# A change to a kernel

A Trainium2 kernel in Tile. Each change is traced through the code before it is run; then its result is given, and at the end why.

## The inputs

From the reference program:

~~~python
kernel_name = 'mk_adaln_d1_jaxref_r4_1ace7e'
~~~

The reference program's inputs, by name, type and shape:

~~~text
L0_attn_hidden_states: float32 [4, 512, 1024]
L0_attn_in_proj_w: float32 [1024, 4096]
L0_attn_conv_w: float32 [2048, 4]
L0_attn_conv_b: float32 [2048]
L0_attn_x_proj_w: float32 [96, 2048]
L0_attn_dt_proj_w: float32 [2048, 64]
L0_attn_dt_bias: float32 [2048]
L0_attn_A_log: float32 [2048, 16]
L0_attn_D_param: float32 [2048]
L0_attn_out_proj_w: float32 [1024, 2048]
L0_attn_dt_ln_w: float32 [64]
L0_attn_B_ln_w: float32 [16]
L0_attn_C_ln_w: float32 [16]
L0_ffn_W_res: float32 [16, 1024]
L0_ffn_W_pre: float32 [4, 1024]
L0_ffn_W_post: float32 [4, 1024]
L0_ffn_H_res_base: float32 [4, 4]
L0_ffn_H_pre_base: float32 [4]
L0_ffn_H_post_base: float32 [4]
L0_ffn_gate: float32 [1]
L0_ffn_W_branch: float32 [256, 256]
L0_c: float32 [4, 1024]
L0_wmod: float32 [1024, 6144]
~~~

## The kernel

This version passes the check below. Parts that the changes do not touch are left out, as marked.

~~~python
from contextlib import ExitStack
import concourse.bass as bass
import concourse.tile as tile
from concourse import mybir
from concourse.masks import make_identity
from concourse._compat import with_exitstack
F32 = mybir.dt.float32
AF = mybir.ActivationFunctionType
ALU = mybir.AluOpType
AX = mybir.AxisListType
PSUM = bass.MemoryType.PSUM
DRAM = bass.MemoryType.DRAM
P = 128
B, T, H = 4, 512, 1024
DIN, N, R, KC = 2048, 16, 64, 4
TB = 256
NH = T // TB
NBLK = B * NH
TT = TB // P
# ... lines 20 to 27 stand in the diff
NTT = B * T // P
SINKHORN_ITERS = 50
INV_TAU = 10.0
EPS_RMS = 1e-06
EPS_LN = 1e-05
EPS_FFN = 1.1920929e-07
SA, CA, GA, SB, CB, GB = range(6)
@with_exitstack
def adaln_block(
    ctx: ExitStack,
    tc: tile.TileContext,
    x: bass.AP,
    c_t: bass.AP,
    wmod: bass.AP,
    in_w: bass.AP,
    out_w: bass.AP,
    xproj_w: bass.AP,
    dtproj_w: bass.AP,
    conv_w: bass.AP,
    conv_b: bass.AP,
    dt_bias: bass.AP,
    d_param: bass.AP,
    a_log: bass.AP,
    ln_w: bass.AP,
    w24: bass.AP,
    base24: bass.AP,
    gate: bass.AP,
    w_branch: bass.AP,
    out: bass.AP,
):
# ... lines 58 to 64 stand in the diff
    make_identity(nc, ident)
    nhalf = const.tile([P, 8], F32, name="nhalf")
    pool.memset(nhalf, -0.5)
    mod_t = const.tile([P, 6, HC, B], F32, name="mod_t")
    x1_dram = [dram.tile([TB, H], F32, name=f"x1_{k}", tag=f"x1_{k}") for k in range(NBLK)]
    def rsqrt(dst, src):
        pool.tensor_tensor(dst, src, nhalf[:, : src.shape[1]], ALU.pow)
    def layernorm_stats(pl, xt, n, name):
        st = pl.tile([P, n, 2, 6], F32, name=f"st_{name}", tag="ln_st")
        mv = pl.tile([P, n, 2], F32, name=f"mv_{name}", tag="ln_mv")
        ve = pl.tile([P, n], F32, name=f"ve_{name}", tag="ln_ve")
        for t in range(n):
            for s in range(2):
                vec.bn_stats(st[:, t, s, :], xt[:, t, s * 512 : (s + 1) * 512])
            vec.bn_aggr(mv[:, t, :], st[:, t, :, :])
        vec.tensor_scalar(ve, mv[:, :, 1], EPS_LN, None, ALU.add)
        rs = pl.tile([P, n], F32, name=f"rs_{name}", tag="ln_rs")
        rsqrt(rs, ve)
        return mv, rs
# ... lines 84 to 93 stand in the diff
        load(ct, c_t)
        sc = p1.tile([P, HC, B], F32, name="sc")
        act.activation(sc, ct, AF.Exp, scale=-1.0)
        vec.tensor_scalar(sc, sc, 1.0, None, ALU.add)
# ... lines 98 to 104 stand in the diff
                for j in range(2):
                    for k in range(HC):
                        pe.matmul(
                            pm[:, 2 * q + j, :],
                            w[:, k, j * P : (j + 1) * P],
                            sc[:, k, :],
                            start=(k == 0),
                            stop=(k == HC - 1),
                        )
            m = mod_t[:, kind]
            if kind in (CA, CB):
                vec.tensor_scalar(m, pm, 1.0, None, ALU.add)
            elif kind in (GA, GB):
                sg = p1.tile([P, HC, B], F32, name=f"sg_{kind}", tag="sg")
                vec.tensor_copy(m, pm)
                vec.tensor_scalar(sg, m, 0.0, 2.0, ALU.is_ge, ALU.mult)
                ab = p1.tile([P, HC, B], F32, name=f"ab_{kind}", tag="ab")
                vec.tensor_scalar(ab, m, -1.0, 0.25, ALU.mult, ALU.max)
                vec.tensor_tensor(ab, ab, m, ALU.max)
                vec.scalar_tensor_tensor(m, sg, -1.0, ab, ALU.add, ALU.mult)
            else:
                vec.tensor_copy(m, pm)
        xpw = p1.tile([P, DC, E], F32, name="xpw")
        dtw = p1.tile([R, DIN], F32, name="dtw")
        cw = p1.tile([P, DC, KC], F32, name="cw")
        cb = p1.tile([P, DC], F32, name="cb")
        dtb = p1.tile([P, DC], F32, name="dtb")
# ... lines 132 to 139 stand in the diff
            load(xpw, xproj_w)
            load(lnw, ln_w.partition_broadcast(P))
            load(dtw, dtproj_w)
            load(dtb, dt_bias)
            load(dpar, d_param)
# ... lines 145 to 239 stand in the diff
            rs = p1.tile([P, TT, 3], F32, name=f"rs_{k}", tag="rs")
            vec.tensor_reduce(rs[:, :, 0:1], sq[:, :, :R], AX.X, ALU.add)
            vec.tensor_reduce(
                rs[:, :, 1:3], sq[:, :, R:].rearrange("p t (s n) -> p t s n", n=N), AX.X, ALU.add
            )
            vec.tensor_scalar(rs[:, :, 0:1], rs[:, :, 0:1], 1.0 / R, EPS_RMS, ALU.mult, ALU.add)
            vec.tensor_scalar(rs[:, :, 1:3], rs[:, :, 1:3], 1.0 / N, EPS_RMS, ALU.mult, ALU.add)
            rr = p1.tile([P, TT, 3], F32, name=f"rr_{k}", tag="rr")
            rsqrt(rr.rearrange("p t s -> p (t s)"), rs.rearrange("p t s -> p (t s)"))
            vec.tensor_tensor(
                ss[:, :, :R], ss[:, :, :R], rr[:, :, 0:1].to_broadcast([P, TT, R]), ALU.mult
            )
            for s in range(2):
                seg = ss[:, :, R + s * N : R + (s + 1) * N]
                vec.tensor_tensor(
# ... lines 255 to 394 stand in the diff
        ps_bc = ph.enter_context(tc.tile_pool(name="ps_bc", bufs=2, space=PSUM))
        ps_tr = ph.enter_context(tc.tile_pool(name="ps_ft", bufs=4, space=PSUM))
        ps_lg = ph.enter_context(tc.tile_pool(name="ps_lg", bufs=2, space=PSUM))
        w24_sb = p1.tile([P, HC, NL], F32, name="w24_sb")
        load(w24_sb, w24)
        base = p1.tile([P, NL], F32, name="base")
        load(base, base24.partition_broadcast(P))
        wbr = p1.tile([P, C // P, C], F32, name="wbr")
        load(wbr, w_branch)
        gt = p1.tile([P, 1], F32, name="gt")
        load(gt, gate.partition_broadcast(P))
        gm = p1.tile([P, 1], F32, name="gm")
        act.activation(gt, gt, AF.Exp, scale=-1.0)
        vec.tensor_scalar(gt, gt, 1.0, None, ALU.add)
        vec.reciprocal(gt, gt)
        vec.tensor_scalar(gm, gt, -1.0, 1.0, ALU.mult, ALU.add)
        ones = p1.tile([P, P], F32, name="ones")
        pool.memset(ones, 1.0)
        x1 = p1.tile([P, NTT, H], F32, name="x1")
        h2 = p1.tile([P, NTT, H], F32, name="h2")
        lg = p1.tile([P, NTT, NL], F32, name="lg")
        rows = {}
        def mod_rows(b, kind):
            t = p1.tile([P, H], F32, name=f"row_{b}_{kind}", tag=f"row_{kind}")
            rows[b, kind] = t
            for q in range(2):
                pb = ps_bc.tile([P, 4, P], F32, name=f"pb_{b}_{kind}_{q}", tag="bc")
                for i in range(4):
                    dg = p2.tile([P, P], F32, name=f"dg_{b}_{kind}_{q}_{i}", tag="dg")
                    vec.tensor_scalar(
                        dg, ident, mod_t[:, kind, 4 * q + i, b : b + 1], None, ALU.mult
                    )
                    pe.matmul(pb[:, i, :], ones, dg, start=True, stop=True)
                act.copy(t[:, q * 512 : (q + 1) * 512], pb.rearrange("p i c -> p (i c)"))
        def front(i):
            b, r = divmod(i, T // P)
            src = x1_dram[i // TT]
            load(x1[:, i, :], src[(i % TT) * P : (i % TT + 1) * P, :])
            mv, rs = layernorm_stats(p2, x1[:, i : i + 1, :], 1, f"f{i}")
            hh = h2[:, i, :]
            vec.tensor_scalar(hh, x1[:, i, :], mv[:, 0, 0:1], rs, ALU.subtract, ALU.mult)
            vec.tensor_tensor(hh, hh, rows[b, CB], ALU.mult)
            pool.tensor_tensor(hh, hh, rows[b, SB], ALU.add)
            junk = p1.tile([P, H], F32, name=f"junk_{i}", tag="junk")
            ms = p2.tile([P, 1], F32, name=f"ms_{i}", tag="ms")
            act.activation(junk, hh, AF.Square, accum_out=ms)
            vec.tensor_scalar(ms, ms, 1.0 / H, EPS_FFN, ALU.mult, ALU.add)
            r2 = p2.tile([P, 1], F32, name=f"r2_{i}", tag="r2")
            rsqrt(r2, ms)
            ht = p2.tile([P, HC, P], F32, name=f"hft_{i}", tag="hft")
            for q in range(2):
                pt = ps_tr.tile([P, 4, P], F32, name=f"pft_{i}_{q}", tag="tr")
                for j in range(4):
                    h0 = (4 * q + j) * P
                    pe.transpose(pt[:, j, :], hh[:, h0 : h0 + P], ident)
                act.copy(ht[:, 4 * q : 4 * q + 4, :], pt)
            pl = ps_lg.tile([P, NL], F32, name=f"plg_{i}", tag="lg")
            for j in range(HC):
                pe.matmul(pl, ht[:, j, :], w24_sb[:, j, :], start=(j == 0), stop=(j == HC - 1))
            vec.scalar_tensor_tensor(lg[:, i, :], pl, r2, base, ALU.mult, ALU.add)
        HT = NTT // 2
        hres = p1.tile([P, NTT, NS, NS], F32, name="hres")
        hpp = p1.tile([P, NTT, 2, NS], F32, name="hpp")
        def sinkhorn(hf):
            ts_ = slice(hf * HT, (hf + 1) * HT)
            sh = [P, HT, NS, NS]
            def small(name):
                return p1.tile([P, HT, NS], F32, name=f"{name}_{hf}")
            z = p1.tile(sh, F32, name=f"z_{hf}")
            w = p1.tile(sh, F32, name=f"zw_{hf}")
            nu, nv, mx, sm = small("nu"), small("nv"), small("mx"), small("sm")
            vec.tensor_scalar(
                z, lg[:, ts_, : NS * NS].rearrange("p t (i j) -> p t i j", j=NS), INV_TAU, None,
                ALU.mult,
            )
            pool.memset(nv, 0.0)
            def over_i(v):
                return v.unsqueeze(2).to_broadcast(sh)
            def over_j(v):
                return v.unsqueeze(3).to_broadcast(sh)
            def half_step(new, old, along_old, along_new, view):
                vec.tensor_tensor(w, z, along_old(old), ALU.subtract)
                vec.tensor_reduce(mx, view(w), AX.X, ALU.max)
                vec.tensor_tensor(w, w, along_new(mx), ALU.subtract)
                act.activation(w, w, AF.Exp)
                vec.tensor_reduce(sm, view(w), AX.X, ALU.add)
                act.activation(sm, sm, AF.Ln)
                vec.tensor_tensor(new, mx, sm, ALU.add)
                yield
            for _ in range(SINKHORN_ITERS):
                yield from half_step(nu, nv, over_i, over_j, lambda a: a)
                yield from half_step(
# ... lines 487 to 489 left out
            vec.tensor_tensor(w, z, over_j(nu), ALU.subtract)
            vec.tensor_tensor(w, w, over_i(nv), ALU.subtract)
            act.activation(w, w, AF.Exp)
            vec.tensor_scalar(hr, w, gt, None, ALU.mult)
            dg = hr.rearrange("p t i j -> p t (i j)")[:, :, 0 : NS * NS : NS + 1]
            vec.tensor_scalar(dg, dg, gm, None, ALU.add)
        def softmaxes(hf):
            ts_ = slice(hf * HT, (hf + 1) * HT)
# ... lines 498 to 500 left out
            src = lg[:, ts_, NS * NS :].rearrange("p t (s n) -> p t s n", n=NS)
            vec.tensor_reduce(s, src, AX.X, ALU.max)
            vec.tensor_tensor(v, src, s.unsqueeze(3).to_broadcast(sh), ALU.subtract)
            act.activation(v, v, AF.Exp)
            vec.tensor_reduce(s, v, AX.X, ALU.add)
            vec.reciprocal(s, s)
            vec.tensor_tensor(v, v, s.unsqueeze(3).to_broadcast(sh), ALU.mult)
        ybr = {}
        def branch(i):
            hs = [h2[:, i, n * C : (n + 1) * C] for n in range(NS)]
            xp = p2.tile([P, C], F32, name=f"xpre_{i}", tag="xpre")
            act.activation(xp, hs[0], AF.Copy, scale=hpp[:, i, 0, 0:1])
            for n in range(1, NS):
                vec.scalar_tensor_tensor(xp, hs[n], hpp[:, i, 0, n : n + 1], xp, ALU.mult, ALU.add)
            pt = ps_tr.tile([P, C // P, P], F32, name=f"pxt_{i}", tag="tr")
            for j in range(C // P):
                pe.transpose(pt[:, j, :], xp[:, j * P : (j + 1) * P], ident)
            xt = p2.tile([P, C // P, P], F32, name=f"xpt_{i}", tag="xpt")
            act.copy(xt, pt)
            py = ps_tr.tile([P, C], F32, name=f"pyb_{i}", tag="tr")
            for j in range(C // P):
                pe.matmul(py, xt[:, j, :], wbr[:, j, :], start=(j == 0), stop=(j == C // P - 1))
            yb = p1.tile([P, C], F32, name=f"yb_{i}", tag="yb", bufs=HT)
            act.copy(yb, py)
            ybr[i] = yb
        def mix(i):
            b = i // (T // P)
            hs = [h2[:, i, n * C : (n + 1) * C] for n in range(NS)]
            o = p2.tile([P, NS, C], F32, name=f"o_{i}", tag="o")
            for n in range(NS):
                act.activation(o[:, n, :], ybr[i], AF.Copy, scale=hpp[:, i, 1, n : n + 1])
                for m in range(NS):
                    vec.scalar_tensor_tensor(
                        o[:, n, :], hs[m], hres[:, i, n, m : m + 1], o[:, n, :], ALU.mult, ALU.add
                    )
            of = o.rearrange("p n c -> p (n c)")
            pool.tensor_tensor(of, of, rows[b, GB], ALU.mult)
            vec.tensor_tensor(of, of, x1[:, i, :], ALU.add)
            r = i % (T // P)
            load(out[b, r * P : (r + 1) * P, :], of)
        for hf in range(2):
            for i in range(hf * HT, (hf + 1) * HT):
                if i % (T // P) == 0:
                    for kind in (CB, SB):
                        mod_rows(i // (T // P), kind)
# ... lines 546 to 548 left out
        while runs:
            for g in list(runs):
                if next(g, runs) is runs:
                    runs.remove(g)
        for i in range(NTT):
            if i % (T // P) == 0:
                mod_rows(i // (T // P), GB)
            branch(i)
            mix(i)
def kernel(**inputs):
# ... lines 559 to 562 left out
    at = {k[len("L0_attn_"):]: v for k, v in a.items() if k.startswith("L0_attn_")}
# ... lines 564 to 566 left out
    arrays = {
        "x": at["hidden_states"],
        "c_t": chunks(a["L0_c"].T),
        "wmod": a["L0_wmod"].reshape(HC, P, 6 * H // TB, TB).transpose(2, 1, 0, 3),
        "in_w": at["in_proj_w"].reshape(HC, P, 2 * NP, TB).transpose(2, 1, 0, 3),
        "out_w": at["out_proj_w"].reshape(HC, P, DC, P).transpose(0, 3, 2, 1),
# ... lines 573 to 589 left out
    args = [
        nc.dram_tensor(k, v.shape, mybir.dt.from_np(v.dtype), kind="ExternalInput").ap()
        for k, v in arrays.items()
    ]
    args.append(nc.dram_tensor("out_dram", (B, T, H), F32, kind="ExternalOutput").ap())
# ... lines 595 to 598 left out
~~~

## The check

Each version is built for the chip and then run in the instruction-level simulator with its race detector on. The run must end, and the outputs must be finite and agree with the reference within bounds. A version can fail by a data race, a semaphore race, a deadlock, NaN or inf, wrong values, a read of memory that it has not written, or a refusal by the build. The simulator fills memory that was never written with NaN and refuses most reads of bytes that still belong to an earlier tile. Tile gives a tile its slot at its first write; tiles of one tag take their slots in the order in which the code first writes them, while other ready work may be reordered; a deadlock over slots is found when the kernel is built.

## Change 1, to the kernel above

~~~diff
--- before.py
+++ after.py
@@ -20,8 +20,10 @@
 HC = H // P
 DC = DIN // P
 NP = DC // 2
-G = 4
-NG = N // G
+PAD = KC - 1
+QC = 4
+NQ = DC // QC
+GB_ = 4
 E = R + 2 * N
 NS, C = 4, 256
 NL = NS * NS + 2 * NS
@@ -58,7 +60,7 @@
     nc = tc.nc
     vec, act, pool, pe = nc.vector, nc.scalar, nc.gpsimd, nc.tensor
     load = nc.sync.dma_start
-    act.preload_act_table_set("natural_log_exp_and_others")
+    act.preload_act_table_set("exp_and_others")
     const = ctx.enter_context(tc.tile_pool(name="const", bufs=1))
     dram = ctx.enter_context(tc.tile_pool(name="dram", bufs=1, space=DRAM))
     ident = const.tile([P, P], F32, name="ident")
@@ -84,10 +86,9 @@
     with ExitStack() as ph:
         p1 = ph.enter_context(tc.tile_pool(name="p1", bufs=1))
         p2 = ph.enter_context(tc.tile_pool(name="p2", bufs=2))
-        ps_mm = ph.enter_context(tc.tile_pool(name="ps_mm", bufs=3, space=PSUM))
-        ps_da = ph.enter_context(tc.tile_pool(name="ps_da", bufs=3, space=PSUM))
-        ps_y = ph.enter_context(tc.tile_pool(name="ps_y", bufs=1, space=PSUM))
-        ps_tr = ph.enter_context(tc.tile_pool(name="ps_tr", bufs=1, space=PSUM))
+        ps_ht = ph.enter_context(tc.tile_pool(name="ps_ht", bufs=2, space=PSUM))
+        ps_da = ph.enter_context(tc.tile_pool(name="ps_da", bufs=2, space=PSUM))
+        ps_mm = ph.enter_context(tc.tile_pool(name="ps_mm", bufs=2, space=PSUM))
         def wtile(name):
             return p1.tile([P, HC, TB], F32, name=name, tag="wts", bufs=3)
         ct = p1.tile([P, HC, B], F32, name="ct")
@@ -98,7 +99,7 @@
         vec.reciprocal(sc, sc)
         vec.tensor_tensor(sc, sc, ct, ALU.mult)
         def modulation(kind):
-            pm = ps_tr.tile([P, HC, B], F32, name=f"pm_{kind}", tag="tr")
+            pm = ps_mm.tile([P, HC, B], F32, name=f"pm_{kind}", tag="mm")
             for q in range(4):
                 w = wtile(f"wm_{kind}_{q}")
                 load(w, wmod[kind * 4 + q])
@@ -132,8 +133,7 @@
         dpar = p1.tile([P, DC], F32, name="dpar")
         aneg = p1.tile([P, DC, N], F32, name="aneg")
         lnw = p1.tile([P, E], F32, name="lnw")
-        hist = p1.tile([P, DC, KC - 1], F32, name="hist")
-        state = p1.tile([P, DC, N], F32, name="state")
+        state = p1.tile([P, N, DC], F32, name="state")
         def load_constants():
             load(cw, conv_w)
             load(cb, conv_b)
@@ -145,95 +145,113 @@
             load(aneg, a_log)
             act.activation(aneg, aneg, AF.Exp)
             vec.tensor_scalar(aneg, aneg, -1.0, None, ALU.mult)
-        def log_sigmoid_exp(t, src):
-            act.activation(t, src, AF.Abs)
-            act.activation(t, t, AF.Exp, scale=-1.0)
-            act.activation(t, t, AF.Ln, bias=1.0)
-            vec.scalar_tensor_tensor(t, src, 0.0, t, ALU.min, ALU.subtract)
-            act.activation(t, t, AF.Exp)
-        xts, hts, xcs, bcs, dtrs = {}, {}, {}, {}, {}
+        def quad_tile(name, tag, bufs):
+            return p1.tile([P, QC, TB], F32, name=name, tag=tag, bufs=bufs)
+        def scratch(name):
+            return quad_tile(name, "tmp", 2)
+        hts, xcs, bts, cts, ets, szs, dts, us, accs, ys = ({} for _ in range(10))
         def stage_norm(k):
             b, half = divmod(k, NH)
-            xt = p1.tile([P, TT, H], F32, name=f"xt_{k}", tag="xt", bufs=2)
-            xts[k] = xt
+            xt = p1.tile([P, TT, H], F32, name=f"xt_{k}", tag="xt")
             load(xt, x[b, half * TB : (half + 1) * TB, :].rearrange("(t p) h -> p t h", p=P))
             mv, rs = layernorm_stats(p2, xt, TT, f"a{k}")
-            xn = p1.tile([P, TT, H], F32, name=f"xn_{k}", tag="xn")
+            nm = p2.tile([P, TT], F32, name=f"nm_{k}", tag="nm")
+            vec.scalar_tensor_tensor(nm, mv[:, :, 0], -1.0, rs, ALU.mult, ALU.mult)
             for t in range(TT):
-                vec.tensor_scalar(
-                    xn[:, t, :], xt[:, t, :], mv[:, t, 0:1], rs[:, t : t + 1],
-                    ALU.subtract, ALU.mult,
+                act.activation(
+                    xt[:, t, :], xt[:, t, :], AF.Identity,
+                    bias=nm[:, t : t + 1], scale=rs[:, t : t + 1],
                 )
-            ht = p2.tile([P, HC, TB], F32, name=f"ht_{k}", tag="ht")
+            ht = p2.tile([P, HC, PAD + TB], F32, name=f"ht_{k}", tag="ht")
             hts[k] = ht
+            if half == 0:
+                pool.memset(ht[:, :, :PAD], 0.0)
+            else:
+                pool.tensor_copy(ht[:, :, :PAD], hts[k - 1][:, :, TB:])
             for q in range(HC // 2):
-                pt = ps_tr.tile([P, 2, TB], F32, name=f"pt_{k}_{q}", tag="tr")
+                pt = ps_mm.tile([P, 2, TB], F32, name=f"pt_{k}_{q}", tag="mm")
                 for j in range(2):
                     for t in range(TT):
                         h0 = (2 * q + j) * P
                         pe.transpose(
-                            pt[:, j, t * P : (t + 1) * P], xn[:, t, h0 : h0 + P], ident
+                            pt[:, j, t * P : (t + 1) * P], xt[:, t, h0 : h0 + P], ident
                         )
                 for j in range(2):
                     i = 2 * q + j
                     act.activation(
-                        ht[:, i, :], pt[:, j, :], AF.Identity,
+                        ht[:, i, PAD:], pt[:, j, :], AF.Identity,
                         bias=mod_t[:, SA, i, b : b + 1], scale=mod_t[:, CA, i, b : b + 1],
                     )
-        def project(k, p, what):
-            w = wtile(f"wi_{what}_{k}_{p}")
+                yield 256
+        def stage_x(k, p):
+            w = wtile(f"wx_{k}_{p}")
             load(w, in_w[p])
-            pp = ps_mm.tile([P, 2, TB], F32, name=f"pp_{what}_{k}_{p}", tag="mm")
-            for j in range(2):
-                for i in range(HC):
-                    pe.matmul(
-                        pp[:, j, :],
-                        w[:, i, j * P : (j + 1) * P],
-                        hts[k][:, i, :],
-                        start=(i == 0),
-                        stop=(i == HC - 1),
-                    )
-            return pp
-        def stage_x(k, p):
-            half = k % NH
-            pp = project(k, p, "x")
-            cs = slice(2 * p, 2 * p + 2)
-            xp = p2.tile([P, 2, TB + KC - 1], F32, name=f"xp_{k}_{p}", tag="xp")
-            if half == 0:
-                pool.memset(xp[:, :, : KC - 1], 0.0)
-            else:
-                pool.tensor_copy(xp[:, :, : KC - 1], hist[:, cs, :])
-            act.copy(xp[:, :, KC - 1 :], pp)
-            if half < NH - 1:
-                pool.tensor_copy(hist[:, cs, :], xp[:, :, TB:])
-            xc = p1.tile([P, 2, TB], F32, name=f"xc_{k}_{p}", tag="xc", bufs=18)
-            xcs[k, p] = xc
+            q = p // 2
+            if p % 2 == 0:
+                xcs[k, q] = quad_tile(f"xc_{k}_{q}", "xc", 6)
+            xc = xcs[k, q]
             for j in range(2):
                 i = 2 * p + j
+                c = i % QC
+                pp = ps_mm.tile([P, PAD + TB], F32, name=f"pp_{k}_{i}", tag="mm")
+                for h in range(HC):
+                    pe.matmul(
+                        pp, w[:, h, j * P : (j + 1) * P], hts[k][:, h, :],
+                        start=(h == 0), stop=(h == HC - 1),
+                    )
+                    if h % 2:
+                        yield 2 * TB
                 act.activation(
-                    xc[:, j, :], pp[:, j, :], AF.Identity,
+                    xc[:, c, :], pp[:, PAD:], AF.Identity,
                     bias=cb[:, i : i + 1], scale=cw[:, i, KC - 1 : KC],
                 )
                 for tap in range(KC - 1):
                     vec.scalar_tensor_tensor(
-                        xc[:, j, :], xp[:, j, tap : tap + TB], cw[:, i, tap : tap + 1],
-                        xc[:, j, :], ALU.mult, ALU.add,
-                    )
-            sg = p1.tile([P, 2, TB], F32, name=f"sx_{k}_{p}", tag="sg_x")
-            log_sigmoid_exp(sg, xc)
-            vec.tensor_tensor(xc, xc, sg, ALU.mult)
+                        xc[:, c, :], pp[:, tap : tap + TB], cw[:, i, tap : tap + 1], xc[:, c, :],
+                        ALU.mult, ALU.add,
+                    )
+            if p % 2:
+                sg = scratch(f"sx_{k}_{q}")
+                act.activation(sg, xc, AF.Tanh, scale=0.5)
+                act.activation(sg, sg, AF.Copy, scale=0.5, bias=0.5)
+                pool.tensor_tensor(xc, xc, sg, ALU.mult)
+        def stage_z(k, q):
+            sz = p1.tile([P, TT, 2, 2 * P], F32, name=f"sz_{k}_{q}", tag="sz", bufs=2)
+            sg = scratch(f"sgz_{k}_{q}").rearrange("p a b -> p (a b)").rearrange(
+                "p (t s c) -> p t s c", t=TT, s=2
+            )
+            for s in range(2):
+                p = 2 * q + s
+                w = wtile(f"wz_{k}_{p}")
+                load(w, in_w[NP + p])
+                pz = ps_mm.tile([P, TT, 2 * P], F32, name=f"pz_{k}_{p}", tag="mm")
+                for t in range(TT):
+                    for h in range(HC):
+                        pe.matmul(
+                            pz[:, t, :], hts[k][:, h, PAD + t * P : PAD + (t + 1) * P], w[:, h, :],
+                            start=(h == 0), stop=(h == HC - 1),
+                        )
+                        if h % 2:
+                            yield 2 * TB
+                act.activation(sg[:, :, s, :], pz, AF.Tanh, scale=0.5)
+                act.copy(sz[:, :, s, :], pz)
+            act.activation(sg, sg, AF.Copy, scale=0.5, bias=0.5)
+            pool.tensor_tensor(sz, sz, sg, ALU.mult)
+            szs[k, q] = sz
         def stage_bc(k):
-            px = ps_tr.tile([P, TT, E], F32, name=f"px_{k}", tag="tr")
+            px = ps_mm.tile([P, TT, E], F32, name=f"px_{k}", tag="mm")
             for t in range(TT):
                 for i in range(DC):
                     pe.matmul(
                         px[:, t, :],
-                        xcs[k, i // 2][:, i % 2, t * P : (t + 1) * P],
+                        xcs[k, i // QC][:, i % QC, t * P : (t + 1) * P],
                         xpw[:, i, :],
                         start=(i == 0),
                         stop=(i == DC - 1),
                     )
-            ss = p1.tile([P, TT, E], F32, name=f"ss_{k}", tag="ss")
+                    if i % 4 == 3:
+                        yield 512
+            ss = p2.tile([P, TT, E], F32, name=f"ss_{k}", tag="ss")
             sq = p1.tile([P, TT, E], F32, name=f"sq_{k}", tag="sq")
             act.copy(ss, px)
             act.activation(sq, ss, AF.Square)
@@ -255,140 +273,222 @@
                     seg, seg, rr[:, :, s + 1 : s + 2].to_broadcast([P, TT, N]), ALU.mult
                 )
             vec.tensor_tensor(ss, ss, lnw.unsqueeze(1).to_broadcast([P, TT, E]), ALU.mult)
-            pt = ps_tr.tile([E, TB], F32, name=f"pe_{k}", tag="tr")
+            pt = ps_mm.tile([E, TB], F32, name=f"pe_{k}", tag="mm")
             for t in range(TT):
                 pe.transpose(pt[:, t * P : (t + 1) * P], ss[:, t, :], ident)
             et = p2.tile([E, TB], F32, name=f"et_{k}", tag="et")
-            dtrs[k] = et
+            ets[k] = et
             act.copy(et, pt)
-            bcd = dram.tile([2 * N, TB], F32, name=f"bcd_{k}", tag=f"bcd_{k}")
-            load(bcd, et[R:E, :])
-            got = []
+            bcd = dram.tile([N, TB], F32, name=f"bcd_{k}", tag=f"bcd_{k}")
+            load(bcd, et[R : R + N, :])
+            bts[k] = bcd
+            cts[k] = ss[:, :, R + N :]
+            yield 256
+        def load_b(k, q, g):
+            t = p1.tile([P, GB_, TB], F32, name=f"b_{k}_{q}_{g}", tag="b", bufs=4)
+            load(t, bts[k][g * GB_ : (g + 1) * GB_, :].partition_broadcast(P))
+            return t
+        def stage_dt(k, q):
+            dv = quad_tile(f"dv_{k}_{q}", "dv", 2)
+            dts[k, q] = dv
             for s in range(2):
-                for g in range(NG):
-                    t = p1.tile([P, G, TB], F32, name=f"bc_{k}_{s}_{g}", tag=f"bc_{s}_{g}")
-                    n0 = s * N + g * G
-                    load(t, bcd[n0 : n0 + G, :].partition_broadcast(P))
-                    got.append(t)
-            bcs[k] = got
-        def stage_scan(k, p):
+                pd = ps_mm.tile([P, 2, TB], F32, name=f"pd_{k}_{q}_{s}", tag="mm")
+                for j in range(2):
+                    i = QC * q + 2 * s + j
+                    pe.matmul(
+                        pd[:, j, :], dtw[:, i * P : (i + 1) * P], ets[k][:R, :],
+                        start=True, stop=True,
+                    )
+                for j in range(2):
+                    i = QC * q + 2 * s + j
+                    act.activation(
+                        dv[:, 2 * s + j, :], pd[:, j, :], AF.Softplus, bias=dtb[:, i : i + 1]
+                    )
+            xc = xcs[k, q]
+            u = quad_tile(f"u_{k}_{q}", "u", 2)
+            us[k, q] = u
+            pool.tensor_tensor(u, dv, xc, ALU.mult)
+            xd = scratch(f"xd_{k}_{q}")
+            for c in range(QC):
+                i = QC * q + c
+                act.activation(xd[:, c, :], xc[:, c, :], AF.Copy, scale=dpar[:, i : i + 1])
+            acc = p1.tile([P, TT, QC * P], F32, name=f"acc_{k}_{q}", tag="acc", bufs=2)
+            accs[k, q] = acc
+            for t in range(TT):
+                pa = ps_mm.tile([P, QC * P], F32, name=f"pa_{k}_{q}_{t}", tag="mm")
+                for c in range(QC):
+                    pe.transpose(
+                        pa[:, c * P : (c + 1) * P], xd[:, c, t * P : (t + 1) * P], ident
+                    )
+                act.copy(acc[:, t, :], pa)
+        def stage_out(k, i):
+            b, half = divmod(k, NH)
+            q = i // 2
+            if i % 2 == 0:
+                ao = p1.tile([P, 2, TB], F32, name=f"ao_{k}_{q}", tag="ao")
+                stage_out.ao = ao
+            ao = stage_out.ao
+            w = p1.tile([P, DC, P], F32, name=f"wo_{k}_{i}", tag="wts", bufs=3)
+            load(w, out_w[i])
+            po = ps_mm.tile([P, TB], F32, name=f"po_{k}_{i}", tag="mm")
+            for d in range(DC):
+                pe.matmul(
+                    po, w[:, d, :], ys[k, d // QC][:, d % QC, :],
+                    start=(d == 0), stop=(d == DC - 1),
+                )
+                if d % 2:
+                    yield 2 * TB
+            act.activation(
+                ao[:, i % 2, :], po, AF.Copy, scale=mod_t[:, GA, i, b : b + 1]
+            )
+            if i % 2:
+                hs = slice(q * 2 * P, (q + 1) * 2 * P)
+                xr = p2.tile([P, TT, 2 * P], F32, name=f"xr_{k}_{q}", tag="xr")
+                load(
+                    xr,
+                    x[b, half * TB : (half + 1) * TB, hs].rearrange("(t p) h -> p t h", p=P),
+                )
+                pt = ps_mm.tile([P, TT, 2, P], F32, name=f"pr_{k}_{q}", tag="mm")
+                for t in range(TT):
+                    for j in range(2):
+                        pe.transpose(pt[:, t, j, :], ao[:, j, t * P : (t + 1) * P], ident)
+                vec.tensor_tensor(xr, pt.rearrange("p t j c -> p t (j c)"), xr, ALU.add)
+                load(x1_dram[k].rearrange("(t p) h -> p t h", p=P)[:, :, hs], xr)
+                yield 256
+        def stage_mod(kind):
+            modulation(kind)
+            yield 2 * HC * TB
+        def run_all(gens):
+            for g in gens:
+                for _ in g:
+                    pass
+        def beside(work, steps):
+            total = sum(cost for _, cost in work)
+            done, step = 0, 0
+            queue = [g for g, _ in work]
+            while True:
+                step += 1
+                while queue and done < total * step / steps:
+                    got = next(queue[0], None)
+                    if got is None:
+                        queue.pop(0)
+                    else:
+                        done += got
+                if step >= steps:
+                    run_all(queue)
+                    queue = []
+                yield
+        def quad(k, q, filler, nxt):
             half = k % NH
-            xc = xcs[k, p]
-            pz = project(k, NP + p, "z")
-            sz = p2.tile([P, 2, TB], F32, name=f"sz_{k}_{p}", tag="sz")
-            log_sigmoid_exp(sz, pz)
-            vec.tensor_tensor(sz, sz, pz, ALU.mult)
-            pd = ps_mm.tile([P, 2, TB], F32, name=f"pd_{k}_{p}", tag="mm")
-            dv = p2.tile([P, 2, TB], F32, name=f"dv_{k}_{p}", tag="dv")
-            for j in range(2):
-                i = 2 * p + j
-                pe.matmul(
-                    pd[:, j, :], dtw[:, i * P : (i + 1) * P], dtrs[k][:R, :], start=True, stop=True
+            dv, u, acc = dts[k, q], us[k, q], accs[k, q]
+            bt = None
+            late = None
+            def collect(n, w):
+                ht = ps_ht.tile([P, TT, QC * P], F32, name=f"hq_{k}_{q}_{n}", tag="hq")
+                for c in range(QC):
+                    for t in range(TT):
+                        pe.transpose(
+                            ht[:, t, c * P : (c + 1) * P], w[:, c, t * P : (t + 1) * P], ident
+                        )
+                def add():
+                    for t in range(TT):
+                        vec.scalar_tensor_tensor(
+                            acc[:, t, :], ht[:, t, :], cts[k][:, t, n : n + 1], acc[:, t, :],
+                            ALU.mult, ALU.add,
+                        )
+                return add
+            for n in range(N):
+                if n % GB_ == 0:
+                    bt = load_b(k, q, n // GB_)
+                w = quad_tile(f"w_{k}_{q}_{n}", "wk", 4)
+                pool.tensor_tensor(
+                    w, u, bt[:, n % GB_, :].unsqueeze(1).to_broadcast([P, QC, TB]), ALU.mult
                 )
-                act.activation(dv[:, j, :], pd[:, j, :], AF.Identity, bias=dtb[:, i : i + 1])
-            ev = p1.tile([P, 2, TB], F32, name=f"ev_{k}_{p}", tag="ev")
-            lv = p1.tile([P, 2, TB], F32, name=f"lv_{k}_{p}", tag="lv")
-            act.activation(ev, dv, AF.Abs)
-            act.activation(ev, ev, AF.Exp, scale=-1.0)
-            act.activation(lv, ev, AF.Ln, bias=1.0)
-            vec.scalar_tensor_tensor(dv, dv, 0.0, lv, ALU.max, ALU.add)
-            vec.tensor_scalar(lv, ev, 1.0, -1.0, ALU.add, ALU.add)
-            vec.tensor_tensor(ev, ev, lv, ALU.subtract)
-            vec.tensor_tensor(dv, dv, ev, ALU.add)
-            u = p2.tile([P, 2, TB], F32, name=f"u_{k}_{p}", tag="u")
-            vec.tensor_tensor(u, dv, xc, ALU.mult)
-            py = ps_y.tile([P, 2, TB], F32, name=f"py_{k}_{p}", tag="y")
-            for j in range(2):
-                i = 2 * p + j
-                for g in range(NG):
-                    w = p1.tile([P, G, TB], F32, name=f"w_{k}_{i}_{g}", tag="wk", bufs=6)
-                    pool.tensor_tensor(
-                        w, bcs[k][g], u[:, j, :].unsqueeze(1).to_broadcast([P, G, TB]), ALU.mult
-                    )
-                    for m in range(G // 2):
-                        da = ps_da.tile([P, 2, TB], F32, name=f"da_{k}_{i}_{g}_{m}", tag="da")
-                        for q in range(2):
-                            n = g * G + 2 * m + q
-                            act.activation(
-                                da[:, q, :], dv[:, j, :], AF.Exp, scale=aneg[:, i, n : n + 1]
-                            )
-                        for q in range(2):
-                            n = g * G + 2 * m + q
-                            h = w[:, 2 * m + q, :]
-                            vec.tensor_tensor_scan(
-                                h, da[:, q, :], h,
-                                state[:, i, n : n + 1] if half else 0.0,
-                                ALU.mult, ALU.add,
-                            )
-                    if half < NH - 1:
-                        act.copy(state[:, i, g * G : (g + 1) * G], w[:, :, TB - 1])
-                    vec.tensor_tensor(w, w, bcs[k][NG + g], ALU.mult)
-                    ns = G
-                    if g == 0:
-                        ns = G // 2
-                        vec.tensor_tensor(w[:, :ns, :], w[:, :ns, :], w[:, ns:, :], ALU.add)
-                    for m in range(ns):
-                        pe.matmul(
-                            py[:, j, :], ident, w[:, m, :],
-                            start=(g == 0 and m == 0),
-                            stop=(g == NG - 1 and m == ns - 1),
-                        )
-                vec.scalar_tensor_tensor(
-                    xc[:, j, :], xc[:, j, :], dpar[:, i : i + 1], py[:, j, :], ALU.mult, ALU.add
-                )
-            pool.tensor_tensor(xc, xc, sz, ALU.mult)
-        def stage_out(k, q):
-            b = k // NH
-            po = ps_mm.tile([P, 2, TB], F32, name=f"po_{k}_{q}", tag="mm")
-            ao = p2.tile([P, 2, TB], F32, name=f"ao_{k}_{q}", tag="ao")
-            for j in range(2):
-                i = 2 * q + j
-                w = p1.tile([P, DC, P], F32, name=f"wo_{k}_{i}", tag="wts", bufs=3)
-                load(w, out_w[i])
-                for d in range(DC):
-                    pe.matmul(
-                        po[:, j, :], w[:, d, :], xcs[k, d // 2][:, d % 2, :],
-                        start=(d == 0), stop=(d == DC - 1),
-                    )
-                act.activation(
-                    ao[:, j, :], po[:, j, :], AF.Copy, scale=mod_t[:, GA, i, b : b + 1]
-                )
-            pt = ps_tr.tile([P, TT, 2, P], F32, name=f"pr_{k}_{q}", tag="tr")
-            for t in range(TT):
+                for s in range(2):
+                    da = ps_da.tile([P, 2, TB], F32, name=f"da_{k}_{q}_{n}_{s}", tag="da")
+                    for j in range(2):
+                        i = QC * q + 2 * s + j
+                        act.activation(
+                            da[:, j, :], dv[:, 2 * s + j, :], AF.Exp, scale=aneg[:, i, n : n + 1]
+                        )
+                    for j in range(2):
+                        i = QC * q + 2 * s + j
+                        h = w[:, 2 * s + j, :]
+                        vec.tensor_tensor_scan(
+                            h, da[:, j, :], h,
+                            state[:, n, i : i + 1] if half else 0.0,
+                            ALU.mult, ALU.add,
+                        )
+                if half < NH - 1:
+                    act.copy(state[:, n, QC * q : QC * (q + 1)], w[:, :, TB - 1])
+                add = collect(n, w)
+                if late:
+                    late()
+                late = add
+                next(filler)
+                if n == N // 2 and nxt:
+                    stage_dt(*nxt)
+            late()
+            pool.tensor_tensor(
+                acc, acc, szs.pop((k, q)).rearrange("p t s c -> p t (s c)"), ALU.mult
+            )
+            y = quad_tile(f"y_{k}_{q}", "y", 5)
+            ys[k, q] = y
+            for s in range(2):
+                py = ps_mm.tile([P, 2, TB], F32, name=f"py_{k}_{q}_{s}", tag="mm")
                 for j in range(2):
-                    pe.transpose(pt[:, t, j, :], ao[:, j, t * P : (t + 1) * P], ident)
-            xo = p1.tile([P, TT, 2 * P], F32, name=f"xo_{k}_{q}", tag="xo")
-            hs = slice(q * 2 * P, (q + 1) * 2 * P)
-            vec.tensor_tensor(
-                xo, pt.rearrange("p t j c -> p t (j c)"), xts[k][:, :, hs], ALU.add
-            )
-            load(x1_dram[k].rearrange("(t p) h -> p t h", p=P)[:, :, hs], xo)
+                    c = 2 * s + j
+                    for t in range(TT):
+                        pe.transpose(
+                            py[:, j, t * P : (t + 1) * P], acc[:, t, c * P : (c + 1) * P], ident
+                        )
+                act.copy(y[:, 2 * s : 2 * s + 2, :], py)
+        XC, ZC, OC = 2 * HC * TB, 4 * HC * TB, DC * TB
+        NC, BC = HC * P, 2 * DC * P
+        def work_of(k):
+            w = []
+            def norm():
+                if k + 1 < NBLK:
+                    w.append((stage_norm(k + 1), NC))
+            def xs(lo, hi):
+                if k + 1 < NBLK:
+                    w.extend((stage_x(k + 1, p), XC) for p in range(lo, hi))
+            def outs(lo, hi):
+                if k > 0:
+                    w.extend((stage_out(k - 1, i), OC + P * (i % 2)) for i in range(lo, hi))
+            norm()
+            xs(0, 1)
+            if k == 0:
+                w.append((stage_mod(GA), 2 * HC * TB))
+            outs(0, 4)
+            xs(1, 2)
+            w.append((stage_z(k, 1), ZC))
+            outs(4, 8)
+            xs(2, 5)
+            w.append((stage_z(k, 2), ZC))
+            xs(5, 8)
+            if k + 1 < NBLK:
+                w.append((stage_bc(k + 1), BC))
+            else:
+                w.extend((stage_mod(kind), 2 * HC * TB) for kind in (SB, CB, GB))
+            w.append((stage_z(k, 3), ZC))
+            if k + 1 < NBLK:
+                w.append((stage_z(k + 1, 0), ZC))
+            return w
         modulation(SA)
         modulation(CA)
-        stage_norm(0)
         load_constants()
-        for p in range(NP):
-            stage_x(0, p)
-        stage_bc(0)
-        modulation(GA)
+        run_all([stage_norm(0)])
+        run_all(stage_x(0, p) for p in range(NP))
+        run_all([stage_bc(0)])
+        stage_dt(0, 0)
+        run_all([stage_z(0, 0)])
         for k in range(NBLK):
-            for p in range(NP):
-                stage_scan(k, p)
-                if k > 0 and p < 2:
-                    stage_out(k - 1, 2 * p)
-                    stage_out(k - 1, 2 * p + 1)
-                if k + 1 < NBLK:
-                    if p == 1:
-                        stage_norm(k + 1)
-                    if 2 <= p < 6:
-                        stage_x(k + 1, 2 * (p - 2))
-                        stage_x(k + 1, 2 * (p - 2) + 1)
-                    if p == 6:
-                        stage_bc(k + 1)
-                elif 2 <= p < 5:
-                    modulation((SB, CB, GB)[p - 2])
-        for q in range(HC // 2):
-            stage_out(NBLK - 1, q)
+            filler = beside(work_of(k), NQ * N)
+            for q in range(NQ):
+                nxt = (k, q + 1) if q + 1 < NQ else (k + 1, 0)
+                quad(k, q, filler, nxt if nxt[0] < NBLK else None)
+        run_all(stage_out(NBLK - 1, i) for i in range(HC))
     with ExitStack() as ph:
         p1 = ph.enter_context(tc.tile_pool(name="f1", bufs=1))
         p2 = ph.enter_context(tc.tile_pool(name="f2", bufs=2))
~~~

### Trace

1. Hunks in order.
- Constants: PAD=3, QC=4, NQ=DC//QC=4, GB_=4. G and NG go.
- Table preload becomes "exp_and_others".
- PSUM pools become ps_ht (2), ps_da (2) and ps_mm (2).
- `modulation` takes its tile from tag "mm".
- `hist` goes, and `state` becomes [P, N, DC].
- The stages become generators. The tags are "tmp" 2, "xc" 6, "sz" 2, "b" 4, "dv" 2, "u" 2, "acc" 2, "wk" 4 and "y" 5, with "wts" still 3.
- ht gains 3 leading columns.
- `stage_z`, `stage_dt`, `quad`, `beside` and `work_of` are new. `stage_out` reads `ys` and reloads x.
- The driver meters filler work over NQ*N = 64 steps per block.

2. PSUM space. hq is 2*512*4 = 4096 B, two banks, times 2 = 4 banks. da is 2048 B times 2 = 2 banks, and mm has at most 2048 B times 2 = 2 banks. The total is 8 of 8. pp is 259*4 = 1036 B, in one bank, and each hq transpose stays inside one 2 KiB half.

3. SBUF space per partition:
- wts 24576, tmp 8192, xt 8192, xc 24576, sz 8192, b 16384.
- dv, u and acc 24576 together; wk 16384; y 20480.
- ht 16576, xpw 6144, dtw 8192.
- xr 4096, ao 2048, ss, sq and et about 4.4 KB, state and aneg 2048, small tiles about 4 KB.

The sum is near 199,000 B. The Trainium skill's SBUF page gives about 208 KiB (212,992 B) usable, so it fits with more than 5 KiB spare.

4. Are the operands legal? GpSimd works on w, u, bt, xc, sg, acc and ht, all SBUF. VectorE takes one PSUM tensor each time: pp in the taps, da in the scan, ht in `add`, pt in the xr add. `AF.Softplus` is a new function. The Trainium skill does not say which set holds it; by its account the back end puts a load before every activation that needs one, so the preload alone decides nothing.

5. Do the three history columns hold the right data? For half 0, `pool.memset(ht[:, :, :PAD], 0.0)` gives zero projections. For half 1, `hts[k - 1][:, :, TB:]` is columns 256..258, the last three tokens at offset PAD. Tap 0 reads pp[0:256] and the current token is pp[3:259]. The convolution lines up.

6. Accumulation groups in one bank: pz t=0 finishes its eight matmuls before t=1 starts, and px does the same. The later start clears bits only, over a finished sum. No partial sum is lost.

7. Names and dictionary keys. `szs.pop((k, q))` needs z(k,q) finished by step 16(q+1). In a middle block the real yields sum as follows: norm 1024, x0 5120, outs 0-3 22016, x1 26112, z1 34304, outs 4-7 51200. Outs cost 4352 for odd i against a declared 4224. The declared total is 103936, or 1624 a step. z1 ends near step 22, before 32. z2 ends at 71680, before 77952 at step 48. z3 is done by step 64. The keys exist.

8. Slots of "sz", "xc" and "tmp". sz(k,2) starts after sz(k,0) is consumed, so two are live. xc has xc[k,1..3] plus xc[k+1,0..2], which is 6. The fourth comes after `stage_dt(k, 1)` at step 9. For tmp, an open sgz and one xd make two. These hold.

9. Slots of "y", bufs=5. Each `stage_out(k, i)` reads `ys[k, d // QC]` for d=0..15, all four quads. So no ys[k-1,*] is released before the matmuls of out(k-1, 7). At the end of quad 0 of block k, y(k,0) takes the fifth slot. At the end of quad 1, y(k,1) is the sixth tile and needs a release. Is out(k-1,7) in the code before step 32 ends?
- k=0: no earlier y tiles exist.
- k=1, 2: the target at step 32 is 51968 and outs end at 51200. Since 51200 < 51968, the loop resumes past out 7. All eight are emitted, and y(k,1) gets a slot.

10. Block k=3 has no norm and no xs. The declared work is outs 16640, z1 8192, outs 16640, z2 8192, three modulations 12288 and z3 8192, which totals 70144. The target at step 32 is 35072. The real progress is outs 0-3 16896, z1 25088, out 4 29184, out 5 33536, then out 6 adds 3*512 = 35072. The test `done < total * step / steps` is then false, so out 6 stops after three yields (six matmuls) and out 7 has not begun. Quad 1 then ends.

11. The code next emits `py_3_1_0` (tag "mm"), its copy into y_3_1, `py_3_1_1`, and its copy into y_3_1. The live y tiles are y_2_0..y_2_3 and y_3_0, five of five. The first write of y_3_1 must therefore wait for a y_2 tile, that is, for the matmuls of out(2,7).

12. Can later work overtake and free it? The two mm slots hold po_2_6 (open) and py_3_1_0. The rest of out 6 is ready and may be reordered ahead; it frees the po_2_6 slot. In code order the next first write on "mm" is py_3_1_1, and its transposes need only acc and ident, so it takes that slot. po_2_7 comes after it on the same tag. Now py_3_1_0 and py_3_1_1 are each held by an `act.copy` into y_3_1; the copies wait for a y slot, the y slot waits for out(2,7), and po_2_7 waits for an mm slot. The cycle is closed. The order of first writes within a tag does not let po_2_7 pass py_3_1_1, so reordering gives no escape.

13. Remaining places. wk has 4 slots, and each w is freed by its hq transposes. hq has 2, and `late` defers `add` by one trip, so two are live and the earlier is released before the third. `cts[k]` lives in ss with bufs 2, enough for k and k+1. ht has bufs 2; z(k,3) is emitted before norm(k+2). state for half 0 is written at `act.copy(state[:, n, ...])` before half 1 reads it.

14. Weighing. The slot cycle in block 3, over tags "y" and "mm", is reached on every schedule and is found while building. The lesser doubt is `AF.Softplus`, where a refusal or inaccuracy cannot be shown from the printed lines. The forecast is a deadlock over slots at the end of quad 1 of the last block.

Verdict before the run: it deadlocks (chance of passing: 6 in 100).

### Result

The version deadlocked.

~~~text
DeadlockException: Deadlock detected!
Tile wm_3_0_19225 (needed by I-19226, InstDMACopy from kernel.py::105) is waiting for a slot of tag 'wts' of pool 'p1' (bufs=3); all of that tag's slots are held by wo_6_7_18859, wz_7_4_18984, wz_7_5_19130.
Tile y_7_1_18766 (needed by I-18772, InstTensorCopy from kernel.py::445) is waiting for a slot of tag 'y' of pool 'p1' (bufs=5); all of that tag's slots are held by y_6_0_15877, y_6_1_16476, y_6_2_17092, y_6_3_17718, y_7_0_18248.
Tile xr_7_1_20041 (needed by I-20042, InstDMACopy from kernel.py::347) is waiting for a slot of tag 'xr' of pool 'p2' (bufs=2); all of that tag's slots are held by xr_6_3_18973, xr_7_0_19991.
Tile po_6_7_18861 (needed by I-18862, InstMatmult from kernel.py::335) is waiting for a slot of tag 'mm' of pool 'ps_mm' (bufs=2); all of that tag's slots are held by py_7_1_0_18767, py_7_1_1_18773.
If the tiles on a line above must be live at the same time, raise bufs= for their tag or give some of them another tag.
  line 695, in kernel: with tile.TileContext(nc) as tc:
~~~

## Trying a fix

Steps 9 to 12 found it, with the last block being 7: y_7_1 waits behind y_6_0 to y_6_3 and y_7_0 on 'y' (bufs=5), while po_6_7 waits behind py_7_1_0 and py_7_1_1. The repair must supply a sixth y slot; draining the outs first would starve z1.

~~~diff
--- before.py
+++ after.py
@@ -433,5 +433,5 @@
                 acc, acc, szs.pop((k, q)).rearrange("p t s c -> p t (s c)"), ALU.mult
             )
-            y = quad_tile(f"y_{k}_{q}", "y", 5)
+            y = quad_tile(f"y_{k}_{q}", "y", 6)
             ys[k, q] = y
             for s in range(2):
~~~

With six slots y_7_1 is written while all y_6 tiles live, so both py copies finish and po_6_7 gets a bank. In block 7 the outs and z1 end at 41984, below the step 48 target of 52608, so y_7_2 finds y_6 tiles released. The slot adds 4096 B to about 198,500 B, under about 208 KiB. Softplus and the numbers, untested so far, are the remaining risk. Chance of passing: 77 in 100.

The patched version passed the check.

The run confirms that a sixth `y` slot breaks the cycle and that the pool still fits. It also settles for the check the doubt over `AF.Softplus` and the numbers. The patched version was not run on a chip. The patch cures the fault and gives up 4096 B of SBUF per partition and no overlap. A sixth slot is not the only repair, though the try says the repair must supply it: the metering is another place, if z1 ends and out 7 has begun by step 32. In block 7 z1 and outs 0 to 6 come to 37632 against a target of 35072, so a new order in `work_of` alone would not do it; the meter would have to run further by then.

## Why change 1 failed

First writes within a tag keep code order, by the stated slot rule. A reader that frees a slot may stand, in the code, behind the write that needs it, as long as it can run ahead of that write. It cannot when a tile that it needs must wait, in its own tag, for tiles whose release depends on that same write. Here `po_6_7` waits for `py_7_1_0` and `py_7_1_1`, and both are released only by copies into `y_7_1`.

Before the change `stage_out` read `xcs`, with 18 slots for two blocks of eight tiles, and was called whole for `p < 2`. No metering could push it behind later first writes.

On a chip. The build stops while the instructions are being ordered, so no program exists and nothing reaches a chip.

The trace in hindsight. The forecast of a deadlock was right. Steps 10 to 12 decided it: the 35072 tie at step 32, then the cycle over `y` and `mm`.

Steps 9 to 12 carry a wrong block number. Step 10 says "Block k=3 has no norm and no xs", but NBLK is 8, so that block is k=7. The tiles called `y_3_1`, `py_3_1_0` and out(2,7) are `y_7_1`, `py_7_1_0` and out(6,7). Step 9's "k=1, 2" should be k=1 to 6, and its arithmetic of 51200 against 51968 holds for all of them. Step 14's "slot cycle in block 3" repeats the slip.

The first result could not settle the doubt about `AF.Softplus`, since the build stopped earlier. The patched version keeps that call and passed.

To carry over. When filler work is metered by declared costs between the steps of a main loop, compute for each kind of block, the last with its different work list included, which filler stage is open at each point where the main loop takes a new slot. Then check that the main loop still has a free slot there, or that the stage which frees one can get every slot it needs, of any tag, without waiting for that write.
